# A change to a kernel

A Trainium2 kernel in Tile for eight cores. Each change is traced through the code before it is run; then its result is given, and at the end why.

## The inputs

From the reference program:

~~~python
kernel_name = 'mk_prb_d2_jaxref_r4_139f95'
~~~

The reference program's inputs, by name, type and shape, before any split over the cores:

~~~text
L0_attn_x: bfloat16 [4, 1024, 256]
L0_attn_W_qkv: bfloat16 [256, 768]
L0_attn_b_qkv: bfloat16 [768]
L0_attn_W_out: bfloat16 [256, 256]
L0_attn_b_out: bfloat16 [256]
L0_ffn_Wq: bfloat16 [256, 256]
L0_ffn_routers: bfloat16 [255, 256]
L0_ffn_leaf_keys: bfloat16 [256, 256]
L0_ffn_leaf_values: bfloat16 [256, 256]
L0_ffn_Wout_w: bfloat16 [256, 256]
L0_ffn_Wout_b: bfloat16 [256]
L1_attn_W_kqv: bfloat16 [256, 768]
L1_attn_b_kqv: bfloat16 [768]
L1_attn_W_o: bfloat16 [256, 256]
L1_attn_b_o: bfloat16 [256]
L1_ffn_router_w: bfloat16 [256, 8]
L1_ffn_gate_w: bfloat16 [8, 256, 256]
L1_ffn_up_w: bfloat16 [8, 256, 256]
L1_ffn_down_w: bfloat16 [8, 256, 256]
L1_ffn_shared_gate_w: bfloat16 [256, 512]
L1_ffn_shared_up_w: bfloat16 [256, 512]
L1_ffn_shared_down_w: bfloat16 [512, 256]
~~~

## The kernel

This version passes the check below.

~~~python
import ml_dtypes
import numpy as np
from concourse import mybir, bass
from concourse.libnrt import PhysicalAddress, get_dma_mask_from_physical, logical_to_physical_core_id
F32 = mybir.dt.float32
BF = mybir.dt.bfloat16
ACT = mybir.ActivationFunctionType
ALU = mybir.AluOpType
AX = mybir.AxisListType
POOL = mybir.EngineType.Pool
def input_shard_spec():
    return {"L0_attn_x": (("core_a", "core_b"), None, None)}
def _bf(a):
    return np.ascontiguousarray(a).astype(ml_dtypes.bfloat16)
def _phys(arm, rank):
    lg = arm.logical - arm.logical % 8 + rank
    return logical_to_physical_core_id(lg, arm.node_id_4, trn_type="TRN2")
def kernel(tc, ins, outs):
    nc = tc.nc
    out = outs[0]
    I = {k: v for k, v in ins.items()}
    par = nc.sync.partition_id() & 1
    kap = np.arange(128)
    mask_np = np.zeros((2, 128, 2, 128), np.float32)
    for p in range(2):
        for q in range(2):
            mask_np[p, :, q] = ((2 * kap + q)[:, None] <= (2 * kap + p)[None, :])
    sel_np = np.zeros((128, 4), np.float32)
    for r in range(4):
        sel_np[32 * r + 16, r] = 1.0
    pm_np = np.zeros((128, 2), np.float32)
    for m in range(2):
        pm_np[:, m] = ((kap // 16) % 2 == m)
    big = 2.0 ** 60
    LO, HI, NOK = 1e-31, 1e31, 8192
    ap_np = np.zeros((128, 16, 32), np.float32)
    bp_np = np.zeros((128, 16, 32), np.float32)
    ng_np = np.zeros((128, 4), np.float32)
    for t in range(128):
        ap_np[t, :, 16 + t % 8] = 1.0
        bp_np[t, :, 16:24] = -big
        bp_np[t, :, 16 + t % 8] = 0.0
    for r in range(4):
        for a in range(4):
            ng_np[32 * r + a, a] = -1.0
    s4_np = np.zeros((128, 32), np.float32)
    for p_ in range(128):
        s4_np[p_, 4 * (p_ // 16) + (p_ % 16) // 4] = 1.0
    m4_np = (kap[:, None] % 4 == np.arange(4)[None, :]).astype(np.float32)
    cons_np = np.concatenate([np.eye(128), s4_np, m4_np, ng_np, sel_np, pm_np, ap_np[:, 0, 16:32], bp_np[:, 0, 16:32]], 1)
    d_con = nc.inline_tensor(_bf(cons_np), "c_con")
    d_mask = nc.inline_tensor(_bf(mask_np), "c_mask")
    g0d = nc.dram_tensor("res0_again", [128, 4, 2, 2, 256], BF, kind="Internal")
    d_cT = nc.dram_tensor("cT_scratch", [2, 8, 256], BF, kind="Internal")
    from contextlib import ExitStack
    with ExitStack() as es:
        P = es.enter_context
        cp = P(tc.sbuf_pool(name="const", bufs=1))
        wk = P(tc.sbuf_pool(name="work", bufs=2))
        def ct(shape, dt, name):
            return cp.tile(shape, dt, name=name)
        con = ct([128, 206], BF, "con")
        nc.scalar.dma_start(out=con[:], in_=d_con[:, :])
        xt = ct([128, 4, 256], BF, "xt")
        gat = [ct([128, 4, 2, 2, 256], BF, f"gat{h}") for h in range(2)]
        for h in range(2):
            for b in range(4):
                (nc.vector if 4 * h + b >= 5 else nc.gpsimd).memset(gat[h][:, b], 0.0)
        xv = I["L0_attn_x"][:, :, :].rearrange("o (j i q) d -> q i (o j) d", q=2, i=128)
        for h in range(2):
            nc.sync.dma_start(out=xt[:, 2 * h:2 * h + 2], in_=xv[bass.ds(par, 1), :, 2 * h:2 * h + 2].rearrange("o i j d -> (o i) j d"))
        ident = con[:, 0:128]
        sel4 = con[:, 128:160]
        m4 = con[:, 160:164]
        negd = con[:, 164:168]
        sel = con[:, 168:172]
        pmb = con[:, 172:174]
        def load_w(name, cols, kb, eng):
            t = ct([128, kb, cols], BF, "w_" + name)
            eng.dma_start(out=t[:], in_=I[name][:, :].rearrange("(k p) c -> p k c", p=128))
            return t
        rout = ct([128, 2, 256], BF, "rout")
        nc.vector.memset(rout[:, 1, :], 0.0)
        nc.scalar.dma_start(out=rout[:, 0, :], in_=I["L0_ffn_routers"][0:128, :])
        nc.scalar.dma_start(out=rout[0:127, 1, :], in_=I["L0_ffn_routers"][128:255, :])
        Wq = load_w("L0_ffn_Wq", 256, 2, nc.scalar)
        Wqkv = load_w("L0_attn_W_qkv", 768, 2, nc.sync)
        bqkv = ct([1, 768], BF, "bqkv")
        nc.scalar.dma_start(out=bqkv[:], in_=I["L0_attn_b_qkv"][:].rearrange("(o n) -> o n", o=1))
        lval = load_w("L0_ffn_leaf_values", 256, 2, nc.sync)
        Wow = load_w("L0_ffn_Wout_w", 256, 2, nc.sync)
        WoutP = ct([128, 4, 256], BF, "WoutP")
        for c in range(2):
            nc.sync.dma_start(out=WoutP[64 * c:64 * c + 64], in_=I["L0_attn_W_out"][:, :].rearrange("(q p) c -> p q c", p=64))
        bo0 = ct([128, 256], BF, "bo0")
        nc.sync.dma_start(out=bo0[:], in_=I["L0_attn_b_out"][:].rearrange("(o n) -> o n", o=1).broadcast_to([128, 256]))
        bo1 = ct([128, 256], BF, "bo1")
        nc.sync.dma_start(out=bo1[:], in_=I["L0_ffn_Wout_b"][:].rearrange("(o n) -> o n", o=1).broadcast_to([128, 256]))
        Wkqv = load_w("L1_attn_W_kqv", 768, 2, nc.sync)
        bkqv = ct([128, 6], BF, "bkqv")
        nc.sync.dma_start(out=bkqv[:], in_=I["L1_attn_b_kqv"][:].rearrange("(m p) -> p m", p=128))
        bk, bv = bkqv[:, 0:2], bkqv[:, 4:6]
        mask = ct([128, 2, 128], BF, "mask")
        nc.sync.dma_start(out=mask[:], in_=d_mask[bass.ds(par, 1), :, :, :].rearrange("o p q c -> (o p) q c"))
        rw = load_w("L1_ffn_router_w", 8, 2, nc.sync)
        sgw = load_w("L1_ffn_shared_gate_w", 512, 2, nc.sync)
        suw = load_w("L1_ffn_shared_up_w", 512, 2, nc.sync)
        sdw = load_w("L1_ffn_shared_down_w", 256, 4, nc.sync)
        gw, uw, dw = [], [], []
        for e in range(8):
            for lst, nm in ((gw, "L1_ffn_gate_w"), (uw, "L1_ffn_up_w"), (dw, "L1_ffn_down_w")):
                t = ct([128, 2, 256], BF, f"{nm}_{e}")
                nc.sync.dma_start(out=t[:], in_=I[nm][e, :, :].rearrange("(k p) c -> p k c", p=128))
                lst.append(t)
        Wo = ct([128, 4, 256], BF, "Wo")
        wo_v = I["L1_attn_W_o"][:, :].rearrange("(m r v d) c -> r d m v c", m=2, r=4, v=2)
        bo = ct([1, 256], BF, "bo")
        nc.sync.dma_start(out=bo[:], in_=I["L1_attn_b_o"][:].rearrange("(o n) -> o n", o=1))
        WoN = load_w("L1_attn_W_o", 256, 2, nc.sync)
        halfneg = ct([128, 4], F32, "halfneg")
        nc.vector.memset(halfneg[:], -0.5)
        ones = ct([1, 128], BF, "ones")
        nc.vector.memset(ones[:], 1.0)
        zrow = ct([1, 512], BF, "zrow")
        nc.vector.memset(zrow[:], 0.0)
        An, Bn, Vn, mxp = [], [], [], []
        for i in range(2):
            for lst, nm, c0 in ((An, "An", 174), (Bn, "Bn", 190)):
                t = ct([128, 16, 32], BF, f"{nm}{i}")
                nc.vector.tensor_copy(t[:, :, 16:32], con[:, c0:c0 + 16].unsqueeze(1).broadcast_to([128, 16, 16]))
                lst.append(t)
            t = ct([128, 16, 32], BF, f"Vn{i}")
            nc.vector.memset(t[:], 0.0)
            nc.vector.memset(t[:, :, 16:17], 1.0)
            Vn.append(t)
            t = ct([128, 4, 32], BF, f"mx{i}")
            nc.vector.memset(t[:], 0.0)
            mxp.append(t)
        pm = ct([128, 2], F32, "pm")
        nc.vector.tensor_copy(pm[:], pmb)
        nc.vector.memset(Wo[:], 0.0)
        for r in range(4):
            for m in range(2):
                nc.sync.dma_start(out=Wo[32 * r:32 * r + 16, 2 * m:2 * m + 2, :], in_=wo_v[r, :, m])
        x1 = ct([128, 4, 256], F32, "x1")
        xnT = ct([128, 4, 2, 128], BF, "xnT")
        x1T = [ct([128, 2, 256], BF, f"x1T{h}") for h in range(2)]
        xall = [ct([128, 2, 2, 256], BF, f"xall{h}") for h in range(2)]
        KT = [ct([128, 2, 4, 128], BF, f"KT{h}") for h in range(2)]
        QE = [ct([128, 2, 2, 256], BF, f"QE{h}") for h in range(2)]
        V = [ct([128, 4, 16, 32], BF, f"V{h}") for h in range(2)]
        res = [ct([128, 2, 256], BF, f"res{h}") for h in range(2)]
        On = [ct([128, 4, 256], BF, f"Onh{h}") for h in range(2)]
        lall = ct([128, 2, 4, 8], F32, "lall")
        ci = ct([1, 16], mybir.dt.int32, "ci")
        flg = ct([1, 8, 16], mybir.dt.int32, "flg")
        nc.gpsimd.memset(flg[:], NOK)
        cc = P(tc.collective(replica_groups=[list(range(8))], sems=5,
                             shared_outs=[t[:] for t in xall] + [t[:] for t in gat] + [flg[:], g0d[:]]))
        def layernorm(src, dst, tiles, nm):
            n = len(tiles)
            st = wk.tile([128, n, 6], F32, name="st" + nm, tag="st")
            mv = wk.tile([128, n, 2], F32, name="mv" + nm, tag="mv")
            rs = wk.tile([128, n], F32, name="rs" + nm, tag="rs")
            ve = wk.tile([128, n], F32, name="ve" + nm, tag="ve")
            for a, j in enumerate(tiles):
                nc.vector.bn_stats(st[:, a, :], src[:, j, :])
                nc.vector.bn_aggr(mv[:, a, :], st[:, a, :])
            nc.vector.tensor_scalar(ve[:], mv[:, :, 1], 1e-5, None, ALU.add)
            nc.gpsimd.tensor_tensor(rs[:], ve[:], halfneg[:, 0:n], ALU.pow)
            for a, j in enumerate(tiles):
                nc.vector.tensor_scalar(dst[:, a, :], src[:, j, :], mv[:, a, 0:1], rs[:, a:a + 1],
                                        ALU.subtract, ALU.mult)
        psum = P(tc.psum_pool(name="psum", bufs=1))
        def s_unit():
            return psum.tile([128, 2, 512], F32, name="S", tag="S", bufs=2)
        def pt(shape, dt, name, tag):
            return psum.tile(shape, dt, name=name, tag=tag)
        alt = [0]
        def galt():
            alt[0] += 1
            return "GA" if alt[0] % 2 else "GB"
        def transposed(src, nm, tag):
            t = pt([128, 2, 256], BF, "tp" + nm, tag)
            for a in range(2):
                for b in range(2):
                    nc.tensor.transpose(t[:, b, a * 128:(a + 1) * 128], src[:, a, b * 128:(b + 1) * 128], ident)
            s = ct([128, 2, 256], BF, "T" + nm)
            nc.scalar.copy(s[:], t[:])
            return s
        def fold(lt, rhs, nm, tag):
            o = ct([128, 2, 256], BF, nm)
            gp = pt([128, 2, 256], F32, "f" + nm, tag)
            for a in range(2):
                for k in range(2):
                    nc.tensor.matmul(gp[:, a, :], lt[:, k, a * 128:(a + 1) * 128], rhs[:, k, :], start=(k == 0), stop=(k == 1))
            nc.scalar.copy(o[:], gp[:])
            return o
        wv = Wqkv[:].rearrange("p k (h c) -> p k h c", c=48)
        bv3 = bqkv[:].rearrange("o (h c) -> o h c", c=48)
        def l0_ln(H):
            xn = wk.tile([128, 2, 256], BF, name="xn", tag="xn")
            layernorm(xt, xn, [2 * H, 2 * H + 1], "a")
            return xn
        def l0_xt(H, a, xn, gt):
            j = 2 * H + a
            tp = pt([128, 2, 128], BF, "xtp", gt())
            for k in range(2):
                nc.tensor.transpose(tp[:, k, :], xn[:, a, k * 128:(k + 1) * 128], ident)
            nc.scalar.copy(xnT[:, j], tp[:])
        def l0_gate(H, a, gt, g):
            j = 2 * H + a
            zp = pt([128, 256], F32, "zp", gt())
            for k in range(2):
                nc.tensor.matmul(zp[:], xnT[:, j, k, :], FV["G"][:, k, :], start=(k == 0), stop=(k == 1))
            nc.scalar.activation(g[:, a], zp[:], ACT.Tanh, scale=0.5)
        def l0_qkv(H, a, gt):
            j = 2 * H + a
            XT = []
            for n3, dst in enumerate((An[a], Bn[a], Vn[a])):
                qp = pt([128, 16, 16], F32, "qp", gt())
                c0 = 16 * n3
                for k in range(2):
                    nc.tensor.matmul(qp[:], xnT[:, j, k, :], wv[:, k, :, c0:c0 + 16], start=(k == 0), stop=False)
                nc.tensor.matmul(qp[:], ones[:], bv3[:, :, c0:c0 + 16], start=False, stop=True)
                nc.scalar.copy(dst[:, :, 0:16], qp[:])
                T = wk.tile([128, 32, 16], BF, name=f"XT{n3}", tag=f"XT{n3}")
                nc.vector.transpose(T[:].rearrange("p t h -> p h t"), dst[:])
                XT.append(T[:].rearrange("p t h -> p (t h)"))
            return XT
        def l0_max(H, a, XT, gt):
            AT, BT, VT = XT
            mx = mxp[a]
            Vg = wk.tile([128, 4, 4, 32], BF, name="Vg", tag="Vg")
            for rp in range(2):
                S1 = s_unit()
                for tb in range(4):
                    for c in range(2):
                        cs = slice(128 * tb + 64 * c, 128 * tb + 64 * c + 64)
                        for q in range(2):
                            r = 2 * rp + q
                            nc.tensor.matmul(S1[64 * c:64 * c + 64, q, 64 * tb:64 * tb + 64], AT[32 * r:32 * r + 32, cs],
                                             BT[32 * r:32 * r + 32, cs], start=True, stop=True, tile_position=(32 * r, 64 * c))
                for tb in range(4):
                    for q in range(2):
                        r = 2 * rp + q
                        nc.tensor.matmul(S1[:, q, 256 + 32 * tb:288 + 32 * tb], VT[32 * r:32 * r + 32, 128 * tb:128 * tb + 128],
                                         ident[32 * r:32 * r + 32, 32 * r:32 * r + 32], start=True, stop=True, tile_position=(32 * r, 0))
                with nc.allow_low_precision("bf16 row max"):
                    nc.vector.tensor_reduce(mx[:, 2 * rp:2 * rp + 2, 0:4], S1[:, :, 0:256].rearrange("p r (b c) -> p r b c", c=64), AX.X, ALU.max)
                nc.scalar.copy(Vg[:, 2 * rp:2 * rp + 2], S1[:, :, 256:384].rearrange("p r (b c) -> p r b c", c=32))
            mtp = pt([128, 128], BF, "mtp", gt())
            nc.tensor.transpose(mtp[:], mx[:].rearrange("p r c -> p (r c)"), ident)
            mxT = wk.tile([128, 128], BF, name="mxT", tag="mxT")
            nc.vector.tensor_copy(mxT[:], mtp[:])
            return Vg, mxT
        def l0_exp(H, a, XT, mxT):
            AT, BT, VT = XT
            Pm = wk.tile([128, 4, 4, 128], BF, name="Pm", tag="Pm")
            for rp in range(2):
                S2 = s_unit()[:].rearrange("p r (b c) -> p r b c", c=128)
                for tb in range(4):
                    cs = slice(128 * tb, 128 * tb + 128)
                    for q in range(2):
                        r = 2 * rp + q
                        nc.tensor.matmul(S2[:, q, tb, :], BT[32 * r:32 * r + 32, cs], AT[32 * r:32 * r + 32, cs],
                                         start=True, stop=False, tile_position=(32 * r, 0))
                    for q in range(2):
                        r = 2 * rp + q
                        nc.tensor.matmul(S2[:, q, tb, :], negd[32 * r:32 * r + 32, tb:tb + 1].broadcast_to([32, 128]),
                                         mxT[32 * r:32 * r + 32, :], start=False, stop=True, tile_position=(32 * r, 0))
                nc.scalar.activation(Pm[:, 2 * rp:2 * rp + 2], S2, ACT.Exp, scale=0.25)
            return Pm
        def l0_tree(H, th):
            f = wk.tile([128, 2, 256, 2], F32, name="f", tag="f", bufs=1)
            nc.vector.tensor_scalar(f[:, :, :, 1], th[:], 0.5, 0.5, ALU.mult, ALU.add)
            nc.vector.tensor_scalar(f[:, :, :, 0], th[:], -0.5, 0.5, ALU.mult, ALU.add)
            def outer(nm, n, k, lo, hi, dt=F32):
                o = wk.tile([128, 2, n * k], dt, name=nm, tag=nm)
                nc.vector.tensor_tensor(o[:].rearrange("p a (n k) -> p a n k", k=k), lo.unsqueeze(3).broadcast_to([128, 2, n, k]), hi, ALU.mult)
                return o
            def lev(l):
                return f[:, :, (1 << l) - 1:(2 << l) - 1, :]
            def flat(l):
                return lev(l).rearrange("p a n b -> p a (n b)")
            P67 = outer("P67", 128, 2, flat(6), lev(7))
            P45 = outer("P45", 32, 2, flat(4), lev(5))
            P23 = outer("P23", 8, 2, flat(2), lev(3))
            P01 = outer("P01", 2, 2, flat(0), lev(1))
            P47 = outer("P47", 64, 4, P45[:], P67[:].rearrange("p a (n k) -> p a n k", k=4))
            P03 = outer("P03", 4, 4, P01[:], P23[:].rearrange("p a (n k) -> p a n k", k=4))
            return outer("lpb", 16, 16, P03[:], P47[:].rearrange("p a (n k) -> p a n k", k=16), BF)
        def l0_lpt(H, lpb, gt):
            lpT = wk.tile([128, 2, 2, 128], BF, name="lpT", tag="lpT")
            ltp = pt([128, 2, 2, 128], BF, "ltp", gt())
            for a in range(2):
                for k in range(2):
                    nc.tensor.transpose(ltp[:, a, k, :], lpb[:, a, k * 128:(k + 1) * 128], ident)
            nc.scalar.copy(lpT[:], ltp[:])
            return lpT
        def l0_back(H, a, Pm, Vg, lpT):
            j = 2 * H + a
            O0 = pt([128, 4, 4, 32], F32, "O0", "O")
            for r in range(4):
                for tb in range(4):
                    nc.tensor.matmul(O0[:, r, tb, 0:17], Pm[:, r, tb, :], Vg[:, r, tb, 0:17], start=True, stop=True)
            R0 = wk.tile([128, 16], F32, name="R0", tag="R0")
            nc.vector.reciprocal(R0[:].rearrange("p (r b) -> p r b", r=4), O0[:, :, :, 16])
            R4 = wk.tile([128, 16, 4], F32, name="R4", tag="R4")
            nc.vector.tensor_tensor(R4[:], R0[:].unsqueeze(2).broadcast_to([128, 16, 4]), m4.unsqueeze(1).broadcast_to([128, 16, 4]), ALU.mult)
            On4 = wk.tile([128, 16, 4, 16], BF, name="On4", tag="On4")
            for c in range(2):
                gs = slice(8 * c, 8 * c + 8)
                nc.vector.tensor_tensor(On4[:, gs], O0[:].rearrange("p r b d -> p (r b) d")[:, gs, 0:16].unsqueeze(2).broadcast_to([128, 8, 4, 16]),
                                        R4[:, gs].unsqueeze(3).broadcast_to([128, 8, 4, 16]), ALU.mult)
            CT = pt([128, 8, 32], F32, "CT", "O")
            for g8 in range(8):
                for c in range(2):
                    nc.tensor.matmul(CT[64 * c:64 * c + 64, g8, :], On4[:, 8 * c + g8].rearrange("p h d -> p (h d)"), sel4, start=True, stop=True,
                                     tile_position=(0, 64 * c))
            cT = wk.tile([128, 64, 4], BF, name="cT", tag="cT")
            (nc.vector.tensor_copy if H else nc.scalar.copy)(cT[:].rearrange("p t h -> p (t h)"), CT[:].rearrange("p b c -> p (b c)"))
            if H:
                aps = [pt([128, 256], F32, "ap", t)[:] for t in ("GA", "Y")]
            else:
                apt = s_unit()
                aps = [apt[:, 0, 0:256], apt[:, 1, 0:256]]
            for k in range(2):
                for c in range(2):
                    nc.tensor.matmul(aps[c][64 * c:64 * c + 64, :], lpT[:, a, k, 64 * c:64 * c + 64], FV["Vp"][:, k, :], start=(k == 0), stop=False,
                                     tile_position=(0, 64 * c))
            for hq in range(4):
                for c in range(2):
                    nc.tensor.matmul(aps[c][64 * c:64 * c + 64, :], cT[64 * c:64 * c + 64, :, hq], WoutP[64 * c:64 * c + 64, hq, :],
                                     start=False, stop=(hq == 3), tile_position=(64 * c, 64 * c))
            for c in range(2):
                nc.vector.tensor_tensor(x1[64 * c:64 * c + 64, j, :], aps[c][64 * c:64 * c + 64, :], xb[64 * c:64 * c + 64, j, :], ALU.add)
        def l0_end(H, gt):
            xm = wk.tile([128, 2, 256], BF, name="xm", tag="xm")
            layernorm(x1, xm, [2 * H, 2 * H + 1], "b")
            for a in range(2):
                tp = pt([128, 2, 128], BF, "xtp2", gt())
                for k in range(2):
                    nc.tensor.transpose(tp[:, k, :], xm[:, a, k * 128:(k + 1) * 128], ident)
                (nc.vector.tensor_copy if H else nc.scalar.copy)(x1T[H][:, :, a * 128:(a + 1) * 128], tp[:])
            for arm in tc.SwitchCoreId([POOL], n=512):
                r = arm.logical % 8
                me = int(arm) % 128
                nsem = 0
                for peer in (r, r ^ 1):
                    ph = _phys(arm, peer)
                    pa = PhysicalAddress.from_phys(ph)
                    mk = get_dma_mask_from_physical(me, ph)
                    cc.remote_dma(xall[H][:, r % 2], x1T[H][:], remote_sem=cc.sems[H], pid=pa.pnc,
                                  routing_id=pa.rid, dma_engine_mask=mk)
                    nsem += bin(get_dma_mask_from_physical(ph, me)).count("1")
                cc.wait_inc(cc.sems[H], nsem, acquire=[xall[H][:]])
        FV = {}
        def prep_gate():
            rT = transposed(rout, "rT", "GA")
            FV["G"] = fold(Wq, rT, "G", "O")
        def prep_leaf():
            lT = transposed(lval, "lT", "GA")
            wT = transposed(Wow, "wT", "O")
            FV["Vp"] = fold(lT, wT, "Vp", "GA")
        def layer0(H, xn, gt, first):
            l0_xt(H, 0, xn, gt)
            XT0 = l0_qkv(H, 0, gt)
            if first:
                prep_gate()
            l0_xt(H, 1, xn, gt)
            th = wk.tile([128, 2, 256], F32, name="th0", tag="th0")
            for a in range(2):
                l0_gate(H, a, gt, th)
            V0, m0 = l0_max(H, 0, XT0, gt)
            lpb = l0_tree(H, th)
            XT1 = l0_qkv(H, 1, gt)
            P0 = l0_exp(H, 0, XT0, m0)
            if first:
                prep_leaf()
            V1, m1 = l0_max(H, 1, XT1, gt)
            lpT = l0_lpt(H, lpb, gt)
            P1 = l0_exp(H, 1, XT1, m1)
            l0_back(H, 0, P0, V0, lpT)
            l0_back(H, 1, P1, V1, lpT)
            l0_end(H, gt)
        def l1_kv(H, gt):
            for i in range(4):
                l1_kv_piece(H, i, gt)
        def l1_kv_piece(H, i, gt):
            if i < 2:
                m = i
                kp = pt([128, 512], F32, "kp", gt())
                for k in range(2):
                    nc.tensor.matmul(kp[:], Wkqv[:, k, m * 128:(m + 1) * 128], xall[H][:, :, k, :], start=(k == 0), stop=(k == 1))
                nc.scalar.activation(KT[H][:, m].rearrange("p (c q) i -> p q c i", q=2), kp[:].rearrange("p (q c i) -> p q c i", q=2, c=2), ACT.Identity, bias=bk[:, m:m + 1])
            else:
                vp = pt([128, 2, 256], F32, "vp", gt())
                for c in range(2):
                    kb = 2 * (i - 2) + c
                    for k in range(2):
                        nc.tensor.matmul(vp[:, c], xall[H][:, c, k, 128 * (i - 2):128 * (i - 2) + 128], Wkqv[:, k, 512:768], start=(k == 0), stop=(k == 1))
                nc.scalar.copy(V[H][:, 2 * (i - 2):2 * (i - 2) + 2, :, 0:16], vp[:].rearrange("p c (h d) -> p c h d", d=16))
        bqf = ct([128, 2], F32, "bqf")
        def l1_q(H, gt):
            for m in range(2):
                qp = pt([128, 256], F32, "qp1", gt())
                for k in range(2):
                    nc.tensor.matmul(qp[:], Wkqv[:, k, 256 + m * 128:256 + (m + 1) * 128], x1T[H][:, k, :], start=(k == 0), stop=(k == 1))
                for v in range(2):
                    nc.vector.tensor_scalar(QE[H][:, m, v], qp[:], bqf[:, m:m + 1], pm[:, v:v + 1], ALU.add, ALU.mult)
        cbcs = [None, None]
        def l1_router(H, gt):
            l1_router_b(H, l1_router_a(H, gt), gt)
        def l1_router_a(H, gt):
            comb = wk.tile([128, 2, 8], BF, name="comb", tag="comb")
            for a in range(2):
                lp = pt([128, 8], F32, "lp", gt())
                for k in range(2):
                    nc.tensor.matmul(lp[:], x1T[H][:, k, a * 128:(a + 1) * 128], rw[:, k, :], start=(k == 0), stop=(k == 1))
                lg = wk.tile([128, 8], F32, name="lg", tag="lg")
                nc.vector.tensor_copy(lg[:], lp[:])
                t8 = wk.tile([128, 8], F32, name="t8", tag="t8")
                nc.vector.max(t8[:], lg[:])
                ng = wk.tile([128, 1], F32, name="ng", tag="ng")
                nc.vector.tensor_scalar(ng[:], t8[:, 0:1], -1.0, None, ALU.mult)
                ex = wk.tile([128, 8], F32, name="ex", tag="ex")
                sm = wk.tile([128, 1], F32, name="sm1", tag="sm1")
                nc.scalar.activation(ex[:], lg[:], ACT.Exp, bias=ng[:], accum_out=sm[:])
                nc.vector.reciprocal(sm[:], sm[:])
                nc.vector.scalar_tensor_tensor(ex[:], lg[:], t8[:, 1:2], ex[:], ALU.is_ge, ALU.mult)
                nc.vector.tensor_scalar(comb[:, a, :], ex[:], sm[:], None, ALU.mult)
            return comb
        def l1_router_b(H, comb, gt):
            ctp = pt([8, 256], BF, "ctp1", gt())
            for a in range(2):
                nc.tensor.transpose(ctp[:, a * 128:(a + 1) * 128], comb[:, a, :], ident)
            cTs = wk.tile([8, 256], BF, name="cTs", tag="cTs")
            nc.vector.tensor_copy(cTs[:], ctp[:])
            nc.sync.dma_start(out=d_cT[H], in_=cTs[:])
            cbc = wk.tile([128, 8, 256], BF, name="cbc", tag="cbc")
            nc.sync.dma_start(out=cbc[:], in_=d_cT[H].unsqueeze(0).broadcast_to([128, 8, 256]))
            cbcs[H] = cbc
        Ys = [None, None]
        blocks = [[(sgw, suw, None, sdw, f, f) for f in range(4)] +
                  [(gw[e], uw[e], e, dw[e], f, f) for e in range(8) for f in range(2)] for _ in range(2)]
        xs_c = {}
        def start_y(H):
            Ys[H] = pt([128, 2, 256], F32, "Y", "Y")
            nc.tensor.matmul(Ys[H][:], zrow[:, 0:128], zrow[:], start=True, stop=False)
        pend = []
        def moe_up(H, gt):
            gwt, uwt, e, dwt, fb, kd = blocks[H].pop(0)
            xu = x1T[H]
            if e is not None:
                if (H, e) not in xs_c:
                    xs = wk.tile([128, 2, 256], BF, name="xs", tag="xs", bufs=4)
                    nc.gpsimd.tensor_tensor(xs[:], x1T[H][:], cbcs[H][:, e, :].unsqueeze(1).broadcast_to([128, 2, 256]), ALU.mult)
                    xs_c[H, e] = xs
                xu = xs_c[H, e]
            gu = pt([128, 2, 256], F32, "gu", gt())
            for k in range(2):
                nc.tensor.matmul(gu[:, 0, :], gwt[:, k, fb * 128:(fb + 1) * 128], x1T[H][:, k, :], start=(k == 0), stop=(k == 1))
            for k in range(2):
                nc.tensor.matmul(gu[:, 1, :], uwt[:, k, fb * 128:(fb + 1) * 128], xu[:, k, :], start=(k == 0), stop=(k == 1))
            th = wk.tile([128, 256], BF, name="th", tag="th", bufs=4)
            nc.scalar.activation(th[:], gu[:, 0, :], ACT.Tanh, scale=0.5)
            sg = wk.tile([128, 256], BF, name="sg", tag="sg", bufs=4)
            nc.vector.scalar_tensor_tensor(sg[:], th[:], 1.0, gu[:, 0, :], ALU.add, ALU.mult)
            hh = wk.tile([128, 256], BF, name="hh", tag="hh", bufs=4)
            nc.vector.scalar_tensor_tensor(hh[:], gu[:, 1, :], 0.5, sg[:], ALU.mult, ALU.mult)
            pend.append((H, hh, dwt, kd))
        def moe_down():
            H, hh, dwt, kd = pend.pop(0)
            if Ys[H] is None:
                start_y(H)
            for a in range(2):
                nc.tensor.matmul(Ys[H][:, a, :], hh[:, a * 128:(a + 1) * 128], dwt[:, kd, :], start=False, stop=False)
        def units_of(H):
            prs = [(H, 0), (H, 2)] + ([(0, 0), (0, 2)] if H else [])
            return [(H, u, n, KH, kk, rp, 128 if (KH == H and kk) else 0, n == len(prs) - 1)
                    for u in range(4) for n, (KH, kk) in enumerate(prs) for rp in range(2)]
        def emit_s(st):
            H, u, n, KH, kk, rp, q0, last = st
            m, v = u // 2, u % 2
            S = s_unit()[:].rearrange("p r (c q) -> p r c q", c=2)
            for c in range(2):
                for q in range(2):
                    r = 2 * rp + q
                    nc.tensor.matmul(S[:, q, c, q0:256], KT[KH][32 * r:32 * r + 32, m, kk + c],
                                     QE[H][32 * r:32 * r + 32, m, v, q0:256], start=True, stop=True, tile_position=(32 * r, 0))
            Pt = wk.tile([128, 2, 512], BF, name="Pt", tag="Pt", bufs=5)
            Pa = Pt[:].rearrange("p r (c q) -> p r c q", c=2)
            nc.scalar.activation(Pa[:, :, :, q0:256], S[:, :, :, q0:256], ACT.Exp, scale=0.25, bias=shift[:])
            if KH == H:
                pv = Pa[:, :, :, q0:q0 + 128]
                nc.vector.tensor_tensor(pv, pv, mask[:].unsqueeze(1).broadcast_to([128, 2, 2, 128]), ALU.mult)
            return Pa
        Os = {}
        def emit_av(st, Pas):
            H, u, n, KH, kk, rp, q0, last = st
            m, v = u // 2, u % 2
            if n == 0:
                Os[H, u] = pt([128, 256], F32, "O", "O" if H or u else "GB")
            O = Os[H, u]
            for c in range(2):
                qc = q0
                for r in range(4):
                    nc.tensor.matmul(O[32 * r:32 * r + 32, qc:256], V[KH][:, kk + c, 8 * m + 2 * r + v, :],
                                     Pas[r // 2][:, r % 2, c, qc:256], start=(n == 0 and c == 0), stop=(last and c == 1), tile_position=(0, 32 * r))
        def norm(H, u, last=False):
            OT = wk.tile([128, 8, 32], F32, name="OT", tag="OT")
            nc.vector.transpose(OT[:].rearrange("p b d -> p (b d)"), Os[H, u][:])
            nc.vector.tensor_scalar(lall[:, H, u], OT[:, :, 16], 1e-36, None, ALU.max)
            if last:
                guard()
            R = wk.tile([128, 8], F32, name="R", tag="R")
            nc.vector.reciprocal(R[:], lall[:, H, u])
            Nb = wk.tile([128, 8, 32], BF, name="Nb", tag="Nb")
            nc.vector.tensor_tensor(Nb[:], OT[:], R[:].unsqueeze(2).broadcast_to([128, 8, 32]), ALU.mult)
            nc.vector.transpose(On[H][:, u], Nb[:].rearrange("p b d -> p (b d)"))
        def exact(H):
            mp = pt([128, 2, 128], BF, "mp", "GB")
            for q in range(2):
                nc.tensor.transpose(mp[:, q], mask[:, q], ident)
            nm = wk.tile([128, 2, 128], BF, name="nm", tag="Vg")
            nc.vector.tensor_scalar(nm[:], mp[:], -big, big, ALU.mult, ALU.add)
            nc.vector.tensor_scalar(QE[H][:], QE[H][:], -0.25, None, ALU.mult)
            nr = 2 - H
            for u in range(4):
                m, v = u // 2, u % 2
                O = Os[H, u] = pt([128, 256], F32, "O", "O")
                for a in range(2):
                    w = 2 * a + 2
                    n = w + 4 * H
                    for r0 in range(0, 4, nr):
                        S = s_unit()[:].rearrange("p r (c k) -> p (r c) k", k=128).rearrange("p (r c) k -> p r c k", r=nr)
                        Pq = wk.tile([128, nr, 8 // nr, 128], BF, name="Pq", tag="Pm")
                        tp = pt([128, nr, 8 // nr, 128], BF, "Ptp", "GA")
                        Pk = wk.tile([128, nr, 8 // nr, 128], BF, name="Pk", tag="Pm")
                        mxr = wk.tile([128, nr], F32, name="mxr", tag="R0")
                        for q in range(nr):
                            r = r0 + q
                            qe = QE[H][32 * r:32 * r + 32, m, v, a * 128:a * 128 + 128]
                            if H:
                                nc.tensor.matmul(S[:, q, 0:4], qe, KT[0][32 * r:32 * r + 32, m], start=True, stop=True, tile_position=(32 * r, 0))
                            nc.tensor.matmul(S[:, q, n - w:n], qe, KT[H][32 * r:32 * r + 32, m, 0:w], start=True, stop=True, tile_position=(32 * r, 0))
                        nc.vector.tensor_tensor(S[:, :, n - 2:n], S[:, :, n - 2:n], nm[:].unsqueeze(1).broadcast_to([128, nr, 2, 128]), ALU.add)
                        nc.vector.tensor_reduce(mxr[:], S[:, :, 0:n], AX.XY, ALU.min)
                        for q in range(nr):
                            nc.scalar.activation(Pq[:, q, 0:n], S[:, q, 0:n], ACT.Exp, scale=-1.0, bias=mxr[:, q:q + 1])
                            for i in range(n):
                                nc.tensor.transpose(tp[:, q, i], Pq[:, q, i], ident)
                        nc.scalar.copy(Pk[:, :, 0:n], tp[:, :, 0:n])
                        for q in range(nr):
                            r = r0 + q
                            for i in range(n):
                                KH, kk = (H, i - n + w) if i >= n - w else (0, i)
                                nc.tensor.matmul(O[32 * r:32 * r + 32, a * 128:a * 128 + 128], V[KH][:, kk, 8 * m + 2 * r + v, :],
                                                 Pk[:, q, i], start=(i == 0), stop=(i == n - 1), tile_position=(0, 32 * r))
                norm(H, u)
        def guard():
            lv = lall[:].rearrange("p h u b -> p (h u b)")
            ok = wk.tile([128, 64], F32, name="ok", tag="ok")
            nc.vector.tensor_scalar(ok[:], lv, LO, None, ALU.is_ge)
            nc.vector.scalar_tensor_tensor(ok[:], lv, HI, ok[:], ALU.is_le, ALU.mult)
            cnt = wk.tile([128, 1], BF, name="cnt", tag="cnt")
            with nc.allow_low_precision("counts up to 64"):
                nc.vector.tensor_reduce(cnt[:], ok[:], AX.X, ALU.add)
            cp_ = pt([1, 1], F32, "cp", "GA")
            nc.tensor.matmul(cp_[:], cnt[:], onec[:], start=True, stop=True)
            nc.vector.tensor_copy(ci[:], cp_[:].broadcast_to([1, 16]))
        def guarded():
            c = nc.values_load(ci[0:1, 0:1], engines=[mybir.EngineType.PE, mybir.EngineType.Activation, mybir.EngineType.DVE])
            with tc.If(c < NOK, preferred_fallthrough_block=True):
                for H in range(2):
                    exact(H)
                    project(H, range(4))
                    add_res(H)
        Zs = {}
        def project(H, us_):
            if 0 in us_:
                Zs[H] = [pt([128, 256], F32, "Z", t) for t in ("Y", "GB")]
            for u in us_:
                for a in range(2):
                    nc.tensor.matmul(Zs[H][a][:], On[H][:, u, a * 128:(a + 1) * 128], Wo[:, u, :], start=(u == 0), stop=(u == 3))
        def close_y(H):
            nc.tensor.matmul(Ys[H][:], zrow[:, 0:128], zrow[:], start=False, stop=True)
            nc.vector.tensor_tensor(x1b[:, 2 * H:2 * H + 2, :], Ys[H][:], x1b[:, 2 * H:2 * H + 2, :], ALU.add)
        def add_res(H):
            for a in range(2):
                nc.vector.tensor_tensor(res[H][:, a, :], Zs[H][a][:], x1b[:, 2 * H + a, :], ALU.add)
        ov = out[:, :, :].rearrange("b (j i p) d -> i b j (p d)", p=2, i=128)
        def send(H, again=False):
            for arm in tc.SwitchCoreId([POOL], n=512):
                r = arm.logical % 8
                me = int(arm) % 128
                ph = _phys(arm, 0)
                pa = PhysicalAddress.from_phys(ph)
                mk = get_dma_mask_from_physical(me, ph)
                to = dict(pid=pa.pnc, routing_id=pa.rid, dma_engine_mask=mk)
                n = sum(2 * bin(get_dma_mask_from_physical(_phys(arm, q), me)).count("1") for q in range(8))
                for a in range(2):
                    cc.remote_dma(gat[H][:, r // 2, a, r % 2], res[H][:, a], remote_sem=cc.sems[2 + H], **to)
                if again:
                    cc.remote_dma(flg[:, r], ci[:], remote_sem=cc.sems[4], **to)
                    cc.remote_dma(g0d[:, r // 2, :, r % 2], res[0][:], remote_sem=cc.sems[4], **to)
                if r == 0:
                    cc.wait_inc(cc.sems[2 + H], n, acquire=[gat[H][:]])
                    if again:
                        cc.wait_inc(cc.sems[4], n, acquire=[g0d[:], flg[:]])
            for a, eng in ((0, nc.sync), (1, nc.scalar if H else nc.sync)):
                eng.dma_start(out=ov[:, :, 2 * H + a, :], in_=gat[H][:, :, a].rearrange("i b p d -> i b (p d)"))
        def redo():
            fm = wk.tile([1, 1], mybir.dt.int32, name="fm", tag="fm")
            nc.vector.tensor_reduce(fm[:], flg[:], AX.XY, ALU.min)
            c = nc.values_load(fm[0:1, 0:1], engines=[mybir.EngineType.SP])
            with tc.If(c < NOK, preferred_fallthrough_block=True):
                for a in range(2):
                    nc.sync.dma_start(out=ov[:, :, a, :], in_=g0d[:, :, a].rearrange("i b p d -> i b (p d)"))
        shift = ct([128, 1], F32, "shift")
        onec = ct([128, 1], BF, "onec")
        nc.vector.memset(onec[:], 1.0)
        nc.vector.memset(shift[:], -24.0)
        xn0 = l0_ln(0)
        xn1 = l0_ln(1)
        xb = ct([128, 4, 256], F32, "xb")
        bo01 = ct([128, 256], F32, "bo01")
        nc.gpsimd.tensor_tensor(bo01[:], bo0[:], bo1[:], ALU.add)
        for h in range(2):
            nc.gpsimd.tensor_tensor(xb[:, 2 * h:2 * h + 2], xt[:, 2 * h:2 * h + 2], bo01[:].unsqueeze(1).broadcast_to([128, 2, 256]), ALU.add)
        yg = [0]
        def gt0():
            yg[0] += 1
            return "GB" if yg[0] % 2 else "Y"
        layer0(0, xn0, gt0, True)
        tc.keep_in_program_order(nc.vector.tensor_copy(bqf[:], bkqv[:, 2:4]))
        b2 = ct([128, 256], F32, "b2")
        x1b = x1
        b2p = pt([128, 256], F32, "b2p", "GB")
        nc.tensor.matmul(b2p[:], ones[:], bo[:], start=True, stop=False)
        for m in range(2):
            nc.tensor.matmul(b2p[:], bv[:, m:m + 1].broadcast_to([128, 128]), WoN[:, m, :], start=False, stop=(m == 1))
        nc.scalar.copy(b2[:], b2p[:])
        nc.gpsimd.tensor_tensor(x1b[:, 0:2], x1[:, 0:2], b2[:].unsqueeze(1).broadcast_to([128, 2, 256]), ALU.add)
        for h in range(2):
            nc.gpsimd.memset(V[h][:], 0.0)
            nc.gpsimd.memset(V[h][:, :, :, 16:17], 1.0)
        gb = lambda: "GB"
        def prologue():
            for i in range(4):
                l1_kv_piece(0, i, gb)
            l1_q(0, gb)
            l1_router(0, gb)
        layer0(1, xn1, lambda: "GA", False)
        prologue()
        with tc.manual_schedule(engines={mybir.EngineType.PE}):
            nc.gpsimd.tensor_tensor(x1b[:, 2:4], x1[:, 2:4], b2[:].unsqueeze(1).broadcast_to([128, 2, 256]), ALU.add)
            us = units_of(0) + units_of(1)
            nu = len(us)
            extra = {}
            for i in range(4):
                extra[11 + i] = [lambda i=i: l1_kv_piece(1, i, galt)]
            extra.setdefault(13, []).append(lambda: l1_q(1, galt))
            cm1 = []
            extra.setdefault(15, []).append(lambda: cm1.append(l1_router_a(1, galt)))
            extra.setdefault(18, []).append(lambda: l1_router_b(1, cm1[0], galt))
            Pts = {0: emit_s(us[0]), 1: emit_s(us[1])}
            skip = {0, 1, 2, 3, 4, 5, 6, 47}
            cur = 0
            lastav = None
            for i in range(nu + 2):
                for f in extra.pop(i, []):
                    f()
                if i == 29:
                    z0 = pt([128, 2, 256], F32, "Z0", galt())
                    for a in range(2):
                        for u in range(4):
                            nc.tensor.matmul(z0[:, a], On[0][:, u, a * 128:(a + 1) * 128], Wo[:, u, :], start=(u == 0), stop=(u == 3))
                    nc.vector.tensor_tensor(res[0][:], z0[:], x1b[:, 0:2], ALU.add)
                    send(0)
                up = 0
                if i < nu and i not in skip:
                    if not blocks[cur] and cur == 0:
                        while pend:
                            moe_down()
                        close_y(0)
                        cur = 1
                    if blocks[cur]:
                        moe_up(cur, galt)
                        up = 1
                if i + 2 < nu:
                    Pts[i + 2] = emit_s(us[i + 2])
                if i >= 2 and i % 2 == 0:
                    st = us[i - 1]
                    emit_av(st, [Pts.pop(i - 2), Pts.pop(i - 1)])
                    if st[7]:
                        if i == nu:
                            assert not blocks[1] and not pend
                            close_y(1)
                            project(1, range(3))
                        norm(st[0], st[1], i == nu)
                while len(pend) > (1 if up else 0):
                    moe_down()
            while blocks[1]:
                moe_up(1, galt)
                if len(pend) > 1:
                    moe_down()
            while pend:
                moe_down()
            for k in sorted(extra):
                for f in extra[k]:
                    f()
            project(1, range(3, 4))
            add_res(1)
            guarded()
            send(1, True)
            redo()
~~~

## The check

Each version is built for the chip and then run in the instruction-level simulator with its race detector on. The run must end, and the outputs must be finite and agree with the reference within bounds. A version can fail by a data race, a semaphore race, a deadlock, NaN or inf, wrong values, a read of memory that it has not written, or a refusal by the build. The simulator fills memory that was never written with NaN and refuses most reads of bytes that still belong to an earlier tile. Tile gives a tile its slot at its first write; tiles of one tag take their slots in the order in which the code first writes them, while other ready work may be reordered; a deadlock over slots is found when the kernel is built.

## Change 1, to the kernel above

~~~diff
--- before.py
+++ after.py
@@ -651,7 +651,6 @@
             for i in range(4):
                 l1_kv_piece(0, i, gb)
             l1_q(0, gb)
-            l1_router(0, gb)
         layer0(1, xn1, lambda: "GA", False)
         prologue()
         with tc.manual_schedule(engines={mybir.EngineType.PE}):
@@ -663,10 +662,13 @@
                 extra[11 + i] = [lambda i=i: l1_kv_piece(1, i, galt)]
             extra.setdefault(13, []).append(lambda: l1_q(1, galt))
             cm1 = []
+            cm0 = []
+            extra[4] = [lambda: cm0.append(l1_router_a(0, galt))]
+            extra[7] = [lambda: l1_router_b(0, cm0[0], galt)]
             extra.setdefault(15, []).append(lambda: cm1.append(l1_router_a(1, galt)))
             extra.setdefault(18, []).append(lambda: l1_router_b(1, cm1[0], galt))
             Pts = {0: emit_s(us[0]), 1: emit_s(us[1])}
-            skip = {0, 1, 2, 3, 4, 5, 6, 47}
+            skip = {0, 1, 2, 3, 4, 12, 47, 30}
             cur = 0
             lastav = None
             for i in range(nu + 2):
~~~

### Trace

1. Hunks in order.
 - Hunk 1 drops `l1_router(0, gb)` from `prologue()`. It touches PSUM tag GB, the tiles `comb`, `lg`, `cTs` and `cbc`, DRAM `d_cT[0]`, and `cbcs[0]`.
 - Hunk 2a adds `cm0`, `extra[4]` with `l1_router_a(0, galt)` and `extra[7]` with `l1_router_b(0, cm0[0], galt)`. PSUM tags now come from `galt`, inside the PE manual schedule.
 - Hunk 2b changes `skip` from {0..6, 47} to {0,1,2,3,4,12,47,30}.

2. Block count. `units_of(0)` gives 4·2·2 = 16 and `units_of(1)` gives 4·4·2 = 32, so nu = 48. Both skip sets hold 8 indices below 48, leaving 40 `moe_up` calls. `blocks` holds 2·(4+16) = 40. At i = 48 no `moe_up` runs, and the i = 47 iteration (skipped, up = 0) has drained `pend`. The assertion `not blocks[1] and not pend` therefore holds.

3. Is `cbcs[0]` set before use? `moe_up` for H = 0 now runs at i = 5..11 and 13..25, which is 7 + 13 = 20. The first four (i = 5..8) are shared blocks with e = None. The first expert is i = 9, and `cbcs[H] = cbc` runs at i = 7. `cm0[0]` is appended at i = 4. The names exist in time.

4. Half switch. At i = 26 `blocks[0]` is empty, so `close_y(0)` runs before the `z0` block at i = 29 reads `x1b[:, 0:2]`. H = 1 shared blocks take i = 26..29, i = 30 is skipped, and experts start at 31. `l1_router_b(1, ...)` at 18 precedes them. The keys 4 and 7 do not overwrite 11..14, 15 or 18.

5. PSUM budget. Tag S has 2 slots of [128,2,512] F32, 4 KiB each, so 4 banks. GA, GB, O and Y take one bank each with bufs = 1. The Trainium skill's PSUM page gives 8 banks of 2 KiB per partition, so all are used and GB has exactly one slot.

6. Which tags does `galt` give at i = 4? `alt = [0]` initially. Layer 0 used `gt0` and `lambda: "GA"`, and the prologue used `gb`, so none of these advanced `alt`. `emit_s` uses `s_unit`. Hence `l1_router_a` is the first `galt` user: a = 0 gets `alt` = 1, "GA"; a = 1 gets `alt` = 2, "GB".

7. Who holds GB at that point? The line is `Os[H, u] = pt([128, 256], F32, "O", "O" if H or u else "GB")`, so `Os[0,0]` lies in GB. At i = 2 the test `i >= 2 and i % 2 == 0` is true and `st = us[1]` = (0, 0, n=0, ...). `emit_av` creates the tile and its matmuls write it, with `start` at c = 0 and no `stop`.
 The second pair, `us[3]` with n = 1 and last = True, is emitted at i = 4. `norm(0, 0)` follows it there and reads `Os[0,0]` through `nc.vector.transpose`.

8. Does the a = 1 router matmul come after that read? At i = 4 the loop body starts with `for f in extra.pop(i, []): f()`. So `lp` of a = 1 is written into GB before the same iteration's `emit_av` and `norm`. Its slot becomes free only when all accessors of `Os[0,0]` have finished: the n = 1 matmuls and the `norm` transpose.

9. Can PE put those matmuls first? The section is under `tc.manual_schedule(engines={mybir.EngineType.PE})`, so PE keeps code order: `lp` matmul (a = 1), then `emit_s(us[6])`, then `emit_av`. The `lp` matmul waits for the slot, and the slot waits for `emit_av` matmuls queued behind it on PE. That closes a cycle through one engine's order. No other GB slot exists.

10. Did the earlier text avoid this? There H = 0's router ran on GB in the prologue, before `Os[0,0]` was created, and the first `galt` call was `moe_up` at i = 7, after `norm(0,0)` at i = 4. The removed call and the new `extra[4]` place a GB tile inside the two-iteration lifetime of `Os[0,0]`.

11. Remaining places. `moe_up` at i = 5 and 6 falls after `norm(0,0)`, so its GA/GB use would not meet this tile. `d_cT[0]` is still written by `cTs` before the `cbc` load, in code order.

12. Weighing. The counts and router data order hold. The slot cycle on GB follows from fixed code order and one buffer, on every schedule, so it should be met when the build assigns slots, before any value or race can matter. The forecast is a deadlock.

Verdict before the run: it deadlocks (chance of passing: 3 in 100).

### Result

The version deadlocked.

~~~text
concourse.bass_interp.DeadlockException: Deadlock detected!
Tile lp_4355 (needed by I-4356, InstMatmult from kernel.py::420) is waiting for a slot of tag 'GB' of pool 'psum' (bufs=1); all of that tag's slots are held by O_4322.
If the tiles on a line above must be live at the same time, raise bufs= for their tag or give some of them another tag.
Core 0, ins I-4357, InstMatmult from kernel.py::420 deadlocked waiting for instruction I-4356, InstMatmult from kernel.py::420 to start in instruction I-4357
Core 0, ins I-4359, InstTensorCopy from kernel.py::422 deadlocked waiting for instruction I-4357, InstMatmult from kernel.py::420 to complete in instruction I-4359
Core 0, ins I-4361, InstMax from kernel.py::424 deadlocked waiting for instruction I-4359, InstTensorCopy from kernel.py::422 to complete in instruction I-4361
Core 0, ins I-4363, InstTensorScalarPtr from kernel.py::426 deadlocked waiting for instruction I-4361, InstMax from kernel.py::424 to complete in instruction I-4363
Core 0, ins I-4366, InstActivation from kernel.py::429 deadlocked waiting for instruction I-4359, InstTensorCopy from kernel.py::422 to complete in instruction I-4366
Core 0, ins I-4366, InstActivation from kernel.py::429 deadlocked waiting for instruction I-4363, InstTensorScalarPtr from kernel.py::426 to complete in instruction I-4366
Core 0, ins I-4367, InstReciprocal from kernel.py::430 deadlocked waiting for instruction I-4366, InstActivation from kernel.py::429 to complete in instruction I-4367
Core 0, ins I-4368, InstTensorScalarPtr from kernel.py::431 deadlocked waiting for instruction I-4366, InstActivation from kernel.py::429 to complete in instruction I-4368
Core 0, ins I-4368, InstTensorScalarPtr from kernel.py::431 deadlocked waiting for instruction I-4359, InstTensorCopy from kernel.py::422 to complete in instruction I-4368
Core 0, ins I-4368, InstTensorScalarPtr from kernels/kernel.p
~~~

## Trying a fix

Steps 8 and 9 found this fault: `lp_4355` is router half a = 1 of `extra[4]`, `O_4322` is `Os[0,0]`, and I-4356 is the matmul waiting for 'GB' (bufs=1). A repair must place that matmul after `norm(0, 0)`; iteration 5 is the first whose `extra` does.

~~~diff
--- before.py
+++ after.py
@@ -664,5 +664,5 @@
             cm1 = []
             cm0 = []
-            extra[4] = [lambda: cm0.append(l1_router_a(0, galt))]
+            extra[5] = [lambda: cm0.append(l1_router_a(0, galt))]
             extra[7] = [lambda: l1_router_b(0, cm0[0], galt)]
             extra.setdefault(15, []).append(lambda: cm1.append(l1_router_a(1, galt)))
~~~

At i = 5 the `emit_av` matmuls and `norm(0, 0)` of i = 4 already precede both `lp` tiles, so GB can be released. `cm0[0]` exists before i = 7, and `cbcs[0]` before the first expert at i = 9. `galt` still gives the router GA and GB, then `moe_up` at i = 5 takes GA; later tiles keep their tags. The block count of 40 is untouched. A hidden fault in the moved router or the new `skip` remains possible but looks unlikely. Chance of passing: 91 in 100.

The patched version passed the check.

The run confirms that `extra[5]` closes the slot cycle and that the kept `skip` set and the moved router pass the check; the patched version was not run on a chip. It cures the fault: both `lp` tiles now follow `norm(0, 0)`. It gives up one iteration of the router's lead, leaving i = 5 and 6 before `l1_router_b` at i = 7. No other place needs mending. The "must" in the try is too strict: a matmul placed before the first write of `Os[0,0]`, as in the kernel before the change, does not meet that cycle either, and the message names another tag as a further way out.

## Why change 1 failed

The rule is that a slot frees only after every accessor of its tile, while `manual_schedule` keeps PE in code order. It comes from Tile, and the message, which shows the slot still held, agrees with it. Before the change, H = 0's router ran in `prologue()` on GB, ahead of `Os[0,0]`, and the first `galt` call was `moe_up` at i = 7, after `norm(0, 0)`.

On a chip. The build stops while the instructions are being ordered, so no program exists and nothing reaches a chip.

The trace in hindsight. The forecast was right. Steps 6 to 9 decided it and hold: the tag parity of `galt`, the lifetime of `Os[0,0]` from i = 2 to the `norm` of i = 4, and PE's fixed order. The recount agrees: 40 `moe_up` calls for 40 blocks, H = 0 at i = 5..11 and 13..25, first expert at i = 9, and 8 PSUM banks in use. The patched version keeps the new `skip` set and the router inside the PE section, one iteration later, so its run bears out what steps 2 to 4 concluded about the counts and the order of `cbcs[0]`.

To carry over. When work that takes a slot is moved into a section with fixed engine order, find the tag of each of its tiles, counting any alternator up to the new call, and check whether all slots of that tag are held by tiles with remaining accessors queued behind the new work.
